# A change to a kernel

A Trainium2 kernel in raw Bass. Each change is traced through the code before it is run; then its result is given, and at the end why.

## The inputs

The reference program's inputs, by name, type and shape:

~~~text
x: float32 [8, 256, 128]
ctx_1024: float32 [8, 1601, 128]
mask_BxS2_bf0: bool [8, 1601]
g_xattn: float32 [1]
g_ffn: float32 [1]
L0_xattn_Wq: float32 [128, 1024]
L0_xattn_bq: float32 [1024]
L0_xattn_Wk: float32 [128, 1024]
L0_xattn_bk: float32 [1024]
L0_xattn_Wv: float32 [128, 1024]
L0_xattn_bv: float32 [1024]
L0_xattn_Wo: float32 [1024, 128]
L0_xattn_bo: float32 [128]
L0_ffn_W1: float32 [8, 128, 512]
L0_ffn_b1: float32 [8, 512]
L0_ffn_W2: float32 [8, 512, 128]
L0_ffn_b2: float32 [8, 128]
L0_ffn_Wr: float32 [128, 8]
L0_ffn_br: float32 [8]
~~~

## The kernel

This version passes the check below. Parts that the changes do not touch are left out, as marked.

~~~python
import concourse.bass as bass
from concourse import mybir
from contextlib import ExitStack
fp32 = mybir.dt.float32
bf16 = mybir.dt.bfloat16
i32 = mybir.dt.int32
u8 = mybir.dt.uint8
ALU = mybir.AluOpType
ACT = mybir.ActivationFunctionType
AX = mybir.AxisListType
P = 128
B, S, D = 8, 256, 128
SK = 1601
H, DK = 16, 64
E, F = 8, 512
QT = S // P
NT = B * QT
PAIRS = H // 2
FC = F // P
W3 = 3 * P
AHEAD = 3
SUMS = 2
SLOTS = 8
TSLOTS = 4
SCALE = DK ** -0.5
MASKED = -1e30 / SCALE
# ... lines 27 to 30 left out
FULL = SK // P
CAP = B * S + (QT + 1) * P
PADS = QT + 1
PADROW = E * CAP
ROW = 2 * D + 1
MT = (B * S + E * (P - 1)) // P
RING = 8
EARLY = ((B - 1) * S - E * (P - 1) + P - 1) // P
# ... lines 39 to 42 left out
NOBODY = 1 << 20
class Count:
    def __init__(self, engine, sem):
        self.engine, self.sem, self.base, self.n = engine, sem, 0, 0
    def up(self, instruction):
        instruction.then_inc(self.sem, 1)
        self.n += 1
    def wait(self):
        self.engine.wait_ge(self.sem, self.base + self.n)
    def enter(self, turn, each):
        self.fixed, self.base, self.n, self.each = self.base + self.n, self.base + self.n + turn * each, 0, each
    def leave(self, turns):
        assert self.n == self.each, (self.n, self.each)
        self.base, self.n = self.fixed + turns * self.each, 0
def settle(engine):
    engine.nop(nofuse=True)
def wait(engine, sem, value):
    if not isinstance(value, int) or value > 0:
        engine.wait_ge(sem, value)
def flamingo_layer(nc, x, ctx_in, mask, g_attn, g_ffn, wq, bq, wk, bk, wv, bv, wo, bo, w1, b1, w2, b2, wr, br, out):
    ctx = ExitStack()
    with ctx:
# ... lines 65 to 68 left out
        def sem(name):
            return ctx.enter_context(nc.semaphore(name))
        sorted_rows = nc.dram_tensor("sorted_rows", (PADROW + P, ROW), fp32, kind="Internal").ap()
        x_nat = sb("x_nat", [P, NT, D])
        ctx_nat = sb("ctx_nat", [P, NT, D])
        x_norm = sb("x_norm", [P, QT, D])
        ctx_now = sb("ctx_now", [P, QT, D])
        in_T = sb("in_T", [P, 2 * S])
        xT, cT = in_T[:, 0:S], in_T[:, S:2 * S]
        q_T = sb("q_T", [P, PAIRS, S])
        k_T = sb("k_T", [P, PAIRS, S])
        v_nat = sb("v_nat", [P, QT, H * DK])
        o_T = sb("o_T", [P, PAIRS, S])
# ... lines 82 to 90 left out
        mask_all = sb("mask_all", [P, B, S], u8)
        mask_rows = sb("mask_rows", [B, S], u8)
        mask_f = sb("mask_f", [B, S])
        blind = sb("blind", [B, S])
# ... lines 95 to 98 left out
        wq_s = sb("wq_s", [P, H * DK])
        wk_s = sb("wk_s", [P, H * DK])
        wv_s = sb("wv_s", [P, H * DK])
# ... lines 102 to 108 left out
        NB = 3 * PAIRS + E * FC
        bias_rows = sb("bias_rows", [NB, P])
        bias_T = sb("bias_T", [P, NB])
        relu_b1 = sb("relu_b1", [P, E, FC])
        relu_col = sb("relu_col", [P, E, FC, E])
        others_p = sb("others_p", [P, E])
        ones_f = sb("ones_f", [P, E])
# ... lines 116 to 121 left out
        ident = sb("ident", [P, P])
        before = sb("before", [P, P], bf16)
# ... lines 124 to 126 left out
        ctx_buf = sb("ctx_buf", [P, FULL + 1, D])
# ... lines 128 to 142 left out
        rows = sb("rows", [P, QT, ROW])
        token_ids = sb("token_ids", [P, NT], i32)
        x2_T = sb("x2_T", [P, S])
# ... lines 146 to 153 left out
        slot_i = sb("slot_i", [P, QT], i32)
        iota_i = sb("iota_i", [P, 64], i32)
# ... lines 156 to 158 left out
        pad_rows = sb("pad_rows", [P, PADS, ROW])
# ... lines 160 to 173 left out
        tile_expert = sb("tile_expert", [1, NTILES], i32)
        tile_row = sb("tile_row", [1, NTILES], i32)
        pad_at = sb("pad_at", [1, E], i32)
# ... lines 177 to 179 left out
        sel = sb("sel", [E, E, P])
        rest_all = sb("rest_all", [P, E, D])
        tile_in = sb("tile_in", [P, RING, ROW])
# ... lines 183 to 188 left out
        ps_s = [pb("ps_s0"), pb("ps_s1")]
# ... lines 190 to 197 left out
        ps_wvo, ps_blind = ps_w[:, 0:D], ps_w[:, S:S + QT * B]
        ps_mean, ps_y = ps_w[:, 0:P], ps_w[:, P:P + D]
        kv_banks, q_banks = [ps_t[0], ps_t[1], ps_o], [ps_q, ps_kv, ps_w]
        ps_x = ps_s
        ps_h = ps_t
        ps_out = [ps_o, ps_kv]
        ps_c = ps_kv[0:E, 0:D]
        ps_rest = ps_kv[0:E, D:2 * D]
# ... lines 206 to 212 stand in the diff
        tails_zero = sem("tails_zero")
        pool_chain, dve_chain = sem("pool_chain"), sem("dve_chain")
        biasT_done, biasT_ready = sem("biasT_done"), sem("biasT_ready")
        tg_ready, tgbo_ready = sem("tg_ready"), sem("tgbo_ready")
        xnorm_ready, ctxnow_ready = sem("xnorm_ready"), sem("ctxnow_ready")
        inT_done, inT_ready = sem("inT_done"), sem("inT_ready")
        first_cT_done, first_cT_ready = sem("first_cT_done"), sem("first_cT_ready")
# ... lines 220 to 225 stand in the diff
        pv_done, oT_kept = sem("pv_done"), sem("oT_kept")
        wo_done, x2_ready = sem("wo_done"), sem("x2_ready")
        residual_ready = sem("residual_ready")
        rows_ready, x2T_done, x2T_kept = sem("rows_ready"), sem("x2T_done"), sem("x2T_kept")
        logits_done, choice_ready, rank_done, slots_ready = (sem("logits_done"), sem("choice_ready"),
                                                             sem("rank_done"), sem("slots_ready"))
        scattered = sem("scattered")
# ... lines 233 to 249 left out
        out_stored = [sem(f"out_stored{r}") for r in range(RING)]
        block = ctx.enter_context(nc.Block())
        @block.sync
        def _(sp):
            x_v = x.rearrange("b (t p) d -> p b t d", p=P)
            c_v = ctx_in[:, 0:S, :].rearrange("b (t p) d -> p b t d", p=P)
            x_d = x_nat[:, :, :].rearrange("p (b t) d -> p b t d", t=QT)
# ... lines 257 to 270 stand in the diff
            sp.dma_start(bo_all[:, :], bo.partition_broadcast(P)).then_inc(ld_small, 16)
            sp.dma_start(br_all[:, :], br.partition_broadcast(P)).then_inc(ld_small, 16)
            sp.dma_start(wr_s[:, :], wr).then_inc(ld_small, 16)
            sp.dma_start(x_nat[:, QT:NT, :], x[1:B].rearrange("b (t p) d -> p (b t) d", p=P)).then_inc(ld_x[1], 16)
            for b in range(1, B):
                sp.dma_start(c_d[:, b], c_v[:, b]).then_inc(ld_c[1], 16)
            sp.dma_start(wo_s[:, :, :], wo.rearrange("(c p) d -> p c d", p=P)).then_inc(ld_wo, 16)
            sp.wait_ge(tails_zero, 1)
            sp.dma_start(ctx_buf[:, 0:FULL], ctx_in[0, 0:FULL * P, :].rearrange("(p j) d -> p j d", p=P)
                         ).then_inc(ld_ctx, 16)
            sp.dma_start(ctx_buf[0:TAIL, FULL], ctx_in[0, FULL * P:SK, :]).then_inc(ld_ctx, 16)
# ... lines 282 to 285 left out
            with sp.Fori(1, B) as b:
                sp.wait_ge(ctx_sum_ready, b)
                sp.dma_start(ctx_buf[:, 0:FULL], ctx_in[bass.ds(b, 1), 0:FULL * P, :].rearrange(
                    "o (p j) d -> p (o j) d", p=P)).then_inc(ld_ctx, 16)
                sp.dma_start(ctx_buf[0:TAIL, FULL:FULL + 1], ctx_in[bass.ds(b, 1), FULL * P:SK, :].rearrange(
                    "o p d -> p o d")).then_inc(ld_ctx, 16)
            sp.wait_ge(const_ready, CONSTS)
            sp.dma_start(sorted_rows[PADROW:PADROW + P, :], pad_rows[:, 0, :]).then_inc(padded, 16)
            sp.wait_ge(pad_ready, 1)
            for e in range(SP_PADS):
                at = sp.value_load(pad_at[0:1, e:e + 1], min_val=0, max_val=PADROW - PADS * P)
                sp.dma_start(sorted_rows[bass.ds(at, PADS * P), :].rearrange("(p t) n -> p t n", p=P),
                             pad_rows[:, :, :]).then_inc(padded, 16)
# ... lines 299 to 316 left out
        def _(pool):
            g = nc.gpsimd
            n = Count(pool, pool_chain)
            n.up(g.memset(ident[:, :], 0.0))
            n.wait()
            g.affine_select(out=ident[:, :], in_=ident[:, :], compare_op=ALU.not_equal, fill=1.0, base=0,
                            pattern=[[-1, P]], channel_multiplier=1).then_inc(ident_ready, 1)
            n.up(g.memset(causal[:, :], 0.0))
# ... lines 325 to 331 stand in the diff
                                fill=MASKED, base=0, pattern=[[-1, P]], channel_multiplier=1
                                ).then_inc(const_ready, 1)
            g.affine_select(out=before[:, :], in_=ones_b[:, :], compare_op=ALU.is_gt, fill=0.0, base=0,
                            pattern=[[1, P]], channel_multiplier=-1).then_inc(const_ready, 1)
            g.memset(mean_w[:, :], 1.0 / SK).then_inc(const_ready, 1)
            g.memset(ones_r[:, :], 1.0).then_inc(const_ready, 1)
            g.memset(relu_b1[:, :, :], 0.0).then_inc(const_ready, 1)
# ... lines 339 to 347 stand in the diff
            g.tensor_scalar(tile_f[:, :], iota_i[0:1, 0:NTILES], 1.0, None, ALU.mult).then_inc(const_ready, 1)
            g.tensor_scalar(steps_f[:, :], iota_i[0:1, 0:B * QT], float(P), None, ALU.mult
# ... lines 350 to 361 stand in the diff
                    settle(pool)
                for t, (lo, hi) in enumerate(((0, P), (P, W3))):
                    g.tensor_scalar(prob[:, slot, lo:hi], prob[:, slot, lo:hi], row_inv[:, slot, t:t + 1], 1.0,
                                    ALU.mult, ALU.mult).then_inc(prob_ready, 1)
            def sum_context(b):
                pool.wait_ge(ld_ctx, 32 * b + 32)
                g.tensor_tensor(ctx_buf[:, 0:6, :], ctx_buf[:, 0:6, :], ctx_buf[:, 6:12, :], ALU.add
                                ).then_inc(half_summed, 1)
                pool.wait_ge(half_summed, b + 1)
                g.tensor_tensor(ctx_buf[:, 9:12, :], ctx_buf[:, 0:3, :], ctx_buf[:, 3:6, :], ALU.add
                                ).then_inc(csum_ready, 1)
            def residual_of(b):
                wait(pool, x2_ready, 2 * b)
                pool.wait_ge(ld_x[1], 16)
                pool.wait_ge(y_kept, b + 1)
                g.tensor_tensor(residual[:, :, :], x_nat[:, bass.ds(b * QT, QT), :],
                                tg_bo[:, None, :].to_broadcast([P, QT, D]), ALU.add).then_inc(base_ready, 1)
# ... lines 379 to 383 left out
                g.tensor_tensor(residual[:, :, :], residual[:, :, :], blind_y[:, :, :], ALU.add
# ... lines 385 to 392 left out
            def batch(b, first=False, last=False):
                for j in range(PAIRS):
                    if not (last and j >= PAIRS - SUMS):
                        for h in range(2):
                            normalise(8 * b + j + SUMS, h, (2 * (j + SUMS) + h) % SLOTS)
# ... lines 398 to 408 left out
            for j in range(SUMS):
# ... lines 410 to 419 left out
            for e in range(SP_PADS, E):
                at = pool.value_load(pad_at[0:1, e:e + 1], min_val=0, max_val=PADROW - PADS * P)
                pool.dma_start(sorted_rows[bass.ds(at, PADS * P), :].rearrange("(p t) n -> p t n", p=P),
                               pad_rows[:, :, :]).then_inc(pool_padded, 16)
            out_rows = out.rearrange("b s d -> (b s) d")
            def store(tile, r):
                pool.wait_ge(out_ready, tile + 1)
                settle(pool)
                g.indirect_dma_start(
                    out=out_rows, out_offset=bass.IndirectOffsetOnAxis(
                        ap=tile_in[:, r, 2 * D:ROW].bitcast(i32), axis=0),
                    in_=tile_out[:, r, :], in_offset=None, bounds_check=B * S - 1, oob_is_err=False
# ... lines 432 to 443 left out
        def _(act):
            s = nc.scalar
            def context_now(b):
                act.wait_ge(ld_c[1], 16 * (B - 1))
                wait(act, inT_done, b)
                s.activation(ctx_now[:, :, :], ctx_nat[:, bass.ds(b * QT, QT), :], ACT.Copy
                             ).then_inc(ctxnow_ready, 1)
            def keep_inT(b):
                act.wait_ge(inT_done, b + 1)
                s.activation(in_T[:, :], ps_q[:, :], ACT.Copy).then_inc(inT_ready, 1)
            def keep_q(p, j, bank=ps_q):
                act.wait_ge(q_done, p + 1)
                s.activation(q_T[:, j, :], bank[:, 0:S], ACT.Identity,
                             bias=bias_T[:, j:j + 1]).then_inc(q_act, 1)
            def keep_kv(p, j, bank=ps_kv):
                act.wait_ge(kv_done, p + 1)
                s.activation(k_T[:, j, :], bank[:, 0:S], ACT.Identity,
                             bias=bias_T[:, PAIRS + j:PAIRS + j + 1]).then_inc(k_kept, 1)
                s.activation(v_nat[:, :, j * P:(j + 1) * P],
                             bank[:, S:2 * S].rearrange("p (t n) -> p t n", t=QT), ACT.Copy).then_inc(v_kept, 1)
            def keep_oT(b, p, j):
                act.wait_ge(pv_done, p + 1)
                wait(act, wo_done, b)
                s.activation(o_T[:, j, :], ps_o[:, 0:S], ACT.Identity,
                             bias=bias_T[:, 2 * PAIRS + j:2 * PAIRS + j + 1]).then_inc(oT_kept, 1)
            def exponential(p, h, slot):
                head = 2 * p + h
                act.wait_ge(max_ready, 2 * head + 2)
                wait(act, probT_done, head + 1 - SLOTS)
                for t, (lo, hi) in enumerate(((0, P), (P, W3))):
                    s.activation(prob[:, slot, lo:hi], masked[:, slot % 2, lo:hi], ACT.Exp,
                                 bias=neg_max[:, slot, t:t + 1], scale=-1.0,
                                 accum_out=row_sum[:, slot, t:t + 1]).then_inc(exp_done, 1)
            def keep_wvT(half):
                act.wait_ge(wvT_done, half + 1)
                s.activation(wv_T[:, half * (PAIRS // 2):(half + 1) * (PAIRS // 2), :],
# ... lines 480 to 492 left out
            def keep_x2T(b):
                act.wait_ge(x2T_done, b + 1)
                s.activation(x2_T[:, :], ps_w[:, S:2 * S], ACT.Copy).then_inc(x2T_kept, 1)
            def batch(b, first=False, last=False):
                for j in range(PAIRS):
# ... lines 498 to 501 left out
                    if not (last and j >= PAIRS - AHEAD):
                        for h in range(2):
                            exponential(8 * b + j + AHEAD, h, (2 * (j + AHEAD) + h) % SLOTS)
                    if not last:
                        if j > 0:
                            if Q_ON_ACT(j - 1):
                                keep_q(8 * (b + 1) + j - 1, j - 1)
# ... lines 509 to 518 left out
                    if last and j == REST_AT + 1:
                        keep_rest(0)
                        keep_rest(1)
                    if j == 0 and not last:
                        keep_inT(b + 1)
                if not last:
                    keep_kv(8 * (b + 1) + 7, 7)
            def keep_rest(half):
# ... lines 527 to 532 stand in the diff
            s.activation(bias_T[:, :], ps_w[:, 0:NB], ACT.Copy).then_inc(biasT_ready, 1)
            act.wait_ge(biasT_ready, 1)
            for j in range(PAIRS):
                if j == X_AT:
# ... lines 537 to 550 stand in the diff
            batch(B - 1, last=True)
            def keep_tileT(tile, r):
                act.wait_ge(tileT_done, tile + 1)
                s.activation(tile_T[:, r % 2, :], ps_x[r % 2][:, 0:P], ACT.Copy).then_inc(tileT_kept, 1)
            def keep_hidden(tile, r):
                act.wait_ge(h_done, tile + 1)
                for c in range(FC):
                    s.activation(hidden[:, r % 2, c * P:(c + 1) * P], ps_h[r % 2][:, c * P:(c + 1) * P], ACT.Relu,
# ... lines 559 to 588 left out
        def _(dve):
            v = nc.vector
            n = Count(dve, dve_chain)
            def inverse_root_step(step, a, y, t, final):
                n.wait()
                if step == 0:
                    n.up(v.tensor_scalar(y.bitcast(i32), a.bitcast(i32), -0.5, RS_MAGIC, ALU.mult, ALU.add))
# ... lines 596 to 599 left out
                else:
                    n.up(v.scalar_tensor_tensor(out=final if step == 9 else y, in0=t, scalar=1.5, in1=y,
                                                op0=ALU.add, op1=ALU.mult))
            def norm_stats(b):
                for t in range(b * QT, (b + 1) * QT):
                    n.up(v.bn_stats(stats[:, t, :], x_nat[:, t, :]))
            def norm_sums(b):
                n.wait()
                for t in range(b * QT, (b + 1) * QT):
                    n.up(v.bn_aggr(mv[:, t, :], stats[:, t, :]))
            def norm_scales(lo, hi, step):
                if step == 0:
                    n.wait()
                    n.up(v.tensor_scalar(rs_a[:, lo:hi], mv[:, lo:hi, 1], EPS, None, ALU.add))
                elif step < 11:
                    inverse_root_step(step - 1, rs_a[:, lo:hi], rs_y[:, lo:hi], rs_t[:, lo:hi], rstd[:, lo:hi])
                else:
                    n.wait()
                    n.up(v.scalar_tensor_tensor(out=nmr[:, lo:hi], in0=mv[:, lo:hi, 0], scalar=-1.0,
                                                in1=rstd[:, lo:hi], op0=ALU.mult, op1=ALU.mult))
            def normalise_x(b):
                wait(dve, inT_done, b)
                for t in range(QT):
                    i = b * QT + t
                    v.tensor_scalar(x_norm[:, t, :], x_nat[:, bass.ds(i, 1), :], rstd[:, bass.ds(i, 1)],
                                    nmr[:, bass.ds(i, 1)], ALU.mult, ALU.add).then_inc(xnorm_ready, 1)
            def mask_of(b):
                for lo, hi, keys in ((0, P, P), (P, W3, S)):
                    n.up(v.scalar_tensor_tensor(out=mask_now[:, lo:hi], in0=mask_all[:, bass.ds(b, 1), 0:keys],
                                                scalar=MASKED, in1=causal[:, lo:hi], op0=ALU.mult, op1=ALU.add))
                n.wait()
            def maximum(p, h, slot):
                head = 2 * p + h
                dve.wait_ge(scores_done, p + 1)
                wait(dve, exp_done, 2 * (head - 1))
                settle(dve)
                for t, (lo, hi) in enumerate(((0, P), (P, W3))):
                    v.tensor_tensor_reduce(out=masked[:, slot % 2, lo:hi], in0=ps_s[slot % 2][:, lo:hi],
                                           in1=mask_now[:, lo:hi], scale=-SCALE, scalar=FLOOR, op0=ALU.add,
                                           op1=ALU.min, accum_out=neg_max[:, slot, t:t + 1]).then_inc(max_ready, 1)
            def fix_sums(p, slot):
                dve.wait_ge(exp_done, 4 * p + 4)
                n.up(v.tensor_scalar(row_fix[:, slot:slot + 2, :], row_sum[:, slot:slot + 2, :], 1e-30, None,
                                     ALU.max))
            def invert_sums(p, slot):
                wait(dve, prob_ready, 4 * (p + 1) - 2 * SLOTS)
                n.wait()
                v.reciprocal(row_inv[:, slot:slot + 2, :], row_fix[:, slot:slot + 2, :]).then_inc(inv_ready, 1)
# ... lines 648 to 652 left out
            def keep_q(p, j, bank=ps_q):
                dve.wait_ge(q_done, p + 1)
                v.tensor_scalar(q_T[:, j, :], bank[:, 0:S], bias_T[:, j:j + 1], None, ALU.add).then_inc(q_dve, 1)
            def second_norm(b, step, bank=ps_w):
                a, y, t_ = rs_a[:, 0:QT], rs_y[:, 0:QT], rs_t[:, 0:QT]
                if step == 0:
# ... lines 659 to 661 left out
                    for t in range(QT):
                        v.scalar_tensor_tensor(out=rows[:, t, 0:D], in0=bank[:, t * D:(t + 1) * D],
                                               scalar=tg[:, 0:1], in1=residual[:, t, :], op0=ALU.mult, op1=ALU.add
                                               ).then_inc(x2_ready, 1)
                    n.up(v.tensor_copy(rows[:, :, 2 * D].bitcast(i32), token_ids[:, bass.ds(b * QT, QT)]))
# ... lines 667 to 675 left out
                elif step == 3:
                    n.wait()
                    n.up(v.tensor_scalar(a, mv2[:, :, 1], EPS, None, ALU.add))
                elif step < 14:
                    inverse_root_step(step - 4, a, y, t_, rstd2[:, :])
# ... lines 681 to 684 left out
                elif step == 15:
                    n.wait()
                    for t in range(QT):
                        v.tensor_scalar(rows[:, t, D:2 * D], rows[:, t, 0:D], rstd2[:, t:t + 1], nmr2[:, t:t + 1],
                                        ALU.mult, ALU.add).then_inc(rows_ready, 1)
            def choose(b, step):
                number = e_less[:, None, :].to_broadcast([P, QT, E])
                if step == 0:
                    dve.wait_ge(logits_done, b + 1)
                    n.up(v.tensor_tensor(logits[:, :, :], ps_lg, br_all[:, None, :].to_broadcast([P, QT, E]), ALU.add))
# ... lines 695 to 712 left out
            def place(b, step):
                if step == 0:
                    dve.wait_ge(rank_done, b + 1)
                    n.wait()
                    n.up(v.tensor_tensor(rank[:, :, :], ps_rk, next_row[:, None, :].to_broadcast([P, QT, E]), ALU.add))
                elif step == 1:
                    n.wait()
                    n.up(v.tensor_tensor(rank[:, :, :], rank[:, :, :], choice[:, :, :], ALU.mult))
                    n.up(v.tensor_tensor(next_row[:, :], next_row[:, :], ps_ct, ALU.add))
# ... lines 722 to 727 left out
            def sum_context(b):
                dve.wait_ge(csum_ready, b + 1)
                wait(dve, mean_done, b)
                v.reduce_sum(ctx_sum[:, :], ctx_buf[:, 9:13, :].rearrange("p j d -> p d j"), AX.X
                             ).then_inc(ctx_sum_ready, 1)
            def bias_columns(step):
                b1_T = bias_T[:, 3 * PAIRS:NB].rearrange("p (e c) -> p e c", e=E)
# ... lines 735 to 741 left out
            def tiles_so_far(extra):
                n.up(v.scalar_tensor_tensor(out=count_1[:, :], in0=next_row[0:1, :], scalar=float(extra),
                                            in1=region[0:1, :], op0=ALU.add, op1=ALU.subtract))
# ... lines 745 to 761 left out
            def first_rows(k0, k1):
                n.up(v.scalar_tensor_tensor(out=tab_f[:, 1, k0:k1], in0=tile_f[:, 0:k1 - k0], scalar=float(P),
                                            in1=tab_f[:, 1, k0:k1], op0=ALU.mult, op1=ALU.add))
            def early_table(step):
# ... lines 766 to 769 left out
                elif step == 1:
                    n.up(v.tensor_tensor_scan(tiles_to[:, :], ones_r[0:1, 0:E], tiles_e[:, :], 0.0, ALU.mult, ALU.add))
                    n.up(v.tensor_scalar(jump[:, :], tiles_e[:, :], -float(P), float(CAP), ALU.mult, ALU.add))
# ... lines 773 to 775 left out
                elif step == 3:
                    jumps_of(0, EARLY)
                    n.up(v.tensor_scalar(before_e[:, :], before_e[:, :], float(EARLY), None, ALU.add))
# ... lines 779 to 786 left out
                elif step == 6:
                    n.up(v.tensor_scalar(tile_row[:, 0:EARLY], tab_f[:, 1, 0:EARLY], float(PADROW), None, ALU.min))
                    n.up(v.tensor_scalar(jump_late[:, :], jump_late[:, :], float(P), float(CAP), ALU.mult, ALU.add))
                elif step == 7:
                    v.engine_nop().then_inc(early_table_ready, 1)
            def late_table(step):
# ... lines 793 to 797 left out
                elif step == 2:
                    n.up(v.tensor_tensor_scan(tiles_to[:, :], ones_r[0:1, 0:E], tiles_e[:, :], 0.0, ALU.mult, ALU.add))
                    n.up(v.scalar_tensor_tensor(out=jump[:, :], in0=tiles_e[:, :], scalar=-float(P),
                                                in1=jump_late[:, :], op0=ALU.mult, op1=ALU.add))
# ... lines 802 to 809 left out
                elif step == 7:
                    n.up(v.tensor_scalar(tile_row[:, EARLY:NTILES], tab_f[:, 1, EARLY:NTILES], start_late[0:1, 0:1],
                                         float(PADROW), ALU.add, ALU.min))
                elif step == 8:
                    v.engine_nop().then_inc(table_ready, 1)
            def between(b, j, at, first, last):
                here = 6 * j + at
                if first:
                    if here < 3 * (B - 2):
                        if here % 3 == 1:
                            norm_stats(2 + here // 3)
                        if here % 3 == 2:
                            norm_sums(2 + here // 3)
                    if 20 <= here < 32:
                        norm_scales(2 * QT, NT, here - 20)
# ... lines 825 to 839 left out
                if last and here == 36:
                    dve.wait_ge(empty_done, 1)
                    v.tensor_tensor(empty[:, :], ps_c, b2_s[:, :], ALU.add).then_inc(empty_kept, 1)
                if last and here == 41:
                    dve.wait_ge(rest_done, 1)
                    v.tensor_tensor(rest[:, :], ps_rest, b2_s[:, :], ALU.add).then_inc(rest_ready, 1)
# ... lines 846 to 848 left out
            def batch(b, first=False, last=False):
                for j in range(PAIRS):
                    p = 8 * b + j
                    ahead = not (last and j >= PAIRS - AHEAD)
                    if j == 0 and not last:
                        normalise_x(b + 1)
                    if not (last and j >= PAIRS - SUMS):
                        fix_sums(p + SUMS, 2 * (j + SUMS) % SLOTS)
                        invert_sums(p + SUMS, 2 * (j + SUMS) % SLOTS)
                    for h in range(2):
                        if ahead:
                            maximum(p + AHEAD, h, (2 * (j + AHEAD) + h) % SLOTS)
# ... lines 861 to 865 left out
                    if not last and j > 0 and not Q_ON_ACT(j - 1):
                        keep_q(8 * (b + 1) + j - 1, j - 1)
                    between(b, j, 4, first, last)
                    between(b, j, 5, first, last)
                    if j == PAIRS - AHEAD - 1 and not last:
                        dve.wait_ge(max_ready, 4 * 8 * (b + 1))
# ... lines 872 to 877 left out
                                                 ).then_inc(blind_ready, 1)
                if not last:
                    keep_q(8 * (b + 1) + 7, 7)
            dve.wait_ge(ld_x[0], 16)
            norm_stats(0)
            norm_sums(0)
            for step in range(12):
# ... lines 885 to 915 stand in the diff
            dve.wait_ge(const_ready, CONSTS)
            with dve.Fori(1, B - 1) as b:
                n.enter(b - 1, PER_BATCH)
                batch(b)
                n.leave(B - 2)
            batch(B - 1, last=True)
            def weights_of(tile, r, part):
# ... lines 923 to 929 left out
            def rest_to(tile, r, turn):
                dve.wait_ge(tile_loaded[r], 16 * turn + 16)
                v.scalar_tensor_tensor(out=tile_in[:, r, 0:D], in0=rest_all[:, bass.ds(expert, 1), :],
                                       scalar=tg[:, 1:2], in1=tile_in[:, r, 0:D], op0=ALU.mult, op1=ALU.add
                                       ).then_inc(based, 1)
            def finish(tile, r):
                dve.wait_ge(y2_done, tile + 1)
                dve.wait_ge(based, tile + 1)
                v.scalar_tensor_tensor(out=tile_out[:, r, :], in0=ps_out[r % 2][:, 0:D], scalar=tg[:, 1:2],
                                       in1=tile_in[:, r, 0:D], op0=ALU.mult, op1=ALU.add).then_inc(out_ready, 1)
# ... lines 940 to 989 left out
            for tile in range(MT - 2, MT):
                finish(tile, tile % RING)
        @block.tensor
        def _(pe):
            t_ = nc.tensor
            def mm(out_, lhsT, rhs, start=True, stop=True, loose=False):
                return t_.matmul(out_, lhsT, rhs, start=start, stop=stop, skip_group_check=loose)
# ... lines 997 to 1026 stand in the diff
                last.then_inc(kv_done, 1)
            def project_kv(b, j):
                p = 8 * b + j
                pe.wait_ge(k_kept, p)
                pe.wait_ge(v_kept, p)
                keys_and_values(j, ps_kv)
# ... lines 1033 to 1046 stand in the diff
                        mine = slice(h * DK, (h + 1) * DK)
                        last = mm(ps_s[h][:, t * P:t * S + (t + 1) * P - t * P], q_T[mine, j, t * P:(t + 1) * P],
                                  k_T[mine, j, 0:(t + 1) * P])
                last.then_inc(scores_done, 1)
            def transpose_probs(p, h, slot):
                head = 2 * p + h
                pe.wait_ge(prob_ready, 2 * head + 2)
                wait(pe, probT_kept, head - 1)
                for i in range(3):
                    last = t_.transpose(ps_t[slot % 2][:, i * P:(i + 1) * P], prob[:, slot, i * P:(i + 1) * P],
                                        ident[:, :])
                last.then_inc(probT_done, 1)
            def values(p, j):
# ... lines 1060 to 1062 left out
                for t in range(QT):
                    for h in range(2):
                        slot = (2 * j + h) % TSLOTS
                        last = mm(ps_o[h * DK:(h + 1) * DK, t * P:S],
                                  v_nat[:, t, (2 * j + h) * DK:(2 * j + h + 1) * DK],
                                  prob_T[:, slot, t * S:t * S + S - t * P], start=t == 0, stop=t == QT - 1)
# ... lines 1069 to 1079 left out
            def norm_transposes(b, upto):
                pe.wait_ge(rows_ready, 2 * b + 2)
                wait(pe, y_kept, upto)
                for t in range(QT):
                    last = t_.transpose(ps_w[:, S + t * P:S + (t + 1) * P], rows[:, t, D:2 * D], ident[:, :])
# ... lines 1085 to 1097 left out
            def wv_transposes(half):
                wait(pe, wvT_kept, half)
                for i in range(PAIRS // 2):
                    c = half * (PAIRS // 2) + i
                    last = t_.transpose(ps_w[:, i * P:(i + 1) * P], wv_s[:, c * P:(c + 1) * P], ident[:, :])
                last.then_inc(wvT_done, 1)
            def wv_through_wo():
                pe.wait_ge(wvT_kept, 2)
                pe.wait_ge(ld_wo, 16)
# ... lines 1107 to 1109 left out
                for t in range(QT):
                    last = t_.transpose(ps_blind[:, t * B:(t + 1) * B], blind[:, t * P:(t + 1) * P], ident[0:B, 0:B])
                last.then_inc(wvo_done, 1)
            def mean_of(b):
                pe.wait_ge(ctx_sum_ready, b + 1)
                wait(pe, x2_ready, 2 * b)
                mm(ps_mean, ctx_sum[:, :], mean_w[:, :]).then_inc(mean_done, 1)
            def mean_through_wvo(b):
                pe.wait_ge(mean_kept, b + 1)
                mm(ps_y, ctx_mean[:, :], wvo[:, :]).then_inc(y_done, 1)
# ... lines 1120 to 1127 stand in the diff
                              start=c + t == 0, stop=c == PAIRS - 1, loose=True)
                if c == PAIRS - 1:
                    last.then_inc(wo_done, 1)
            def rest_product():
                pe.wait_ge(empty_kept, 1)
                mm(ps_rest, others_p[0:E, :], empty[:, :]).then_inc(rest_done, 1)
            def rest_everywhere():
                pe.wait_ge(rest_ready, 1)
                pe.wait_ge(slots_ready, B - 1)
                for half in range(2):
                    for i in range(E // 2):
                        last = mm(ps_all[half][:, i * D:(i + 1) * D], sel[:, half * (E // 2) + i, :], rest[:, :])
# ... lines 1140 to 1151 left out
            def batch(b, first=False, last=False):
                for j in range(PAIRS):
                    p = 8 * b + j
                    if not (last and j >= PAIRS - AHEAD):
                        scores(p + AHEAD, (j + AHEAD) % PAIRS, b + (j + AHEAD) // PAIRS)
# ... lines 1157 to 1175 left out
                    if last:
                        for e in EMPTY_AT.get(j, ()):
# ... lines 1178 to 1199 left out
                    project_q(b + 1, 7)
                    project_kv(b + 1, 7)
            pe.wait_ge(ident_ready, 1)
            pe.wait_ge(ld_c[0], 16)
            for t in range(QT):
                last = t_.transpose(ps_s[0][:, t * P:(t + 1) * P], ctx_nat[:, t, :], ident[:, :])
            last.then_inc(first_cT_done, 1)
# ... lines 1207 to 1226 stand in the diff
                transpose_probs(0, h, h)
            batch(0, first=True)
            pe.wait_ge(ld_small, 16 * 5)
            with pe.Fori(1, B - 1) as b:
                batch(b)
            batch(B - 1, last=True)
            def tile_transpose(tile, r, turn):
                pe.wait_ge(tile_loaded[r], 16 * turn + 16)
                wait(pe, tileT_kept, tile - 1)
                t_.transpose(ps_x[r % 2][:, 0:P], tile_in[:, r, D:2 * D], ident[:, :]).then_inc(tileT_done, 1)
# ... lines 1237 to 1274 left out
                    first_product(tile, (EARLY + r) % RING)
                    tile_transpose(tile + 1, (EARLY + r + 1) % RING, i + (EARLY + r + 1) // RING)
                    pe.wait_ge(w2_ready, tile)
                    second_product(tile - 1, (EARLY + r - 1) % RING)
            pe.wait_ge(w2_ready, MT)
            second_product(MT - 1, (MT - 1) % RING)
def Q_ON_ACT(j):
# ... lines 1282 to 1288 stand in the diff
_INS = ['x', 'ctx_1024', 'mask_BxS2_bf0', 'g_xattn', 'g_ffn', 'L0_xattn_Wq', 'L0_xattn_bq', 'L0_xattn_Wk', 'L0_xattn_bk',
        'L0_xattn_Wv', 'L0_xattn_bv', 'L0_xattn_Wo', 'L0_xattn_bo', 'L0_ffn_W1', 'L0_ffn_b1', 'L0_ffn_W2', 'L0_ffn_b2',
        'L0_ffn_Wr', 'L0_ffn_br']
def kernel(**inputs):
    import numpy as np
    import concourse.bacc as bacc
    from concourse.bass_utils import run_bass_kernel_spmd
# ... lines 1296 to 1301 left out
    result = nc.dram_tensor("out_0", (B, S, D), fp32, kind="ExternalOutput").ap()
# ... lines 1303 to 1305 left out
~~~

## The check

Each version is built for the chip and then run in the instruction-level simulator with its race detector on. The run must end, and the outputs must be finite and agree with the reference within bounds. A version can fail by a data race, a semaphore race, a deadlock, NaN or inf, wrong values, a read of memory that it has not written, or a refusal by the build. The simulator fills memory that was never written with NaN and refuses most reads of bytes that still belong to an earlier tile.

## Change 1, to the kernel above

~~~diff
--- before.py
+++ after.py
@@ -206,7 +206,8 @@
         ps_all = [ps_kv, ps_w]
         ld_x = [sem(f"ld_x{b}") for b in range(2)]
         ld_c = [sem(f"ld_c{b}") for b in range(2)]
-        ld_wq, ld_wk, ld_wv, ld_wo = sem("ld_wq"), sem("ld_wk"), sem("ld_wv"), sem("ld_wo")
+        ld_wq, ld_wk, ld_wv = ([sem(f"ld_w{n}{half}") for half in range(2)] for n in "qkv")
+        ld_wo, ld_mask0 = sem("ld_wo"), sem("ld_mask0")
         ld_bias, ld_small, ld_mask, ld_ffn = sem("ld_bias"), sem("ld_small"), sem("ld_mask"), sem("ld_ffn")
         ld_ctx = sem("ld_ctx")
         ident_ready, const_ready = sem("ident_ready"), sem("const_ready")
@@ -220,6 +221,7 @@
         q_done, kv_done = sem("q_done"), sem("kv_done")
         k_kept, v_kept = sem("k_kept"), sem("v_kept")
         q_act, q_dve = sem("q_act"), sem("q_dve")
+        q_first = sem("q_first")
         scores_done, max_ready, exp_done = sem("scores_done"), sem("max_ready"), sem("exp_done")
         inv_ready, prob_ready = sem("inv_ready"), sem("prob_ready")
         probT_done, probT_kept = sem("probT_done"), sem("probT_kept")
@@ -257,14 +259,14 @@
             c_d = ctx_nat[:, :, :].rearrange("p (b t) d -> p b t d", t=QT)
             sp.dma_start(x_d[:, 0], x_v[:, 0]).then_inc(ld_x[0], 16)
             sp.dma_start(c_d[:, 0], c_v[:, 0]).then_inc(ld_c[0], 16)
-            sp.dma_start(wk_s[:, :], wk).then_inc(ld_wk, 16)
-            for i, (b_, n) in enumerate(((bq, PAIRS), (bk, PAIRS), (bv, PAIRS))):
-                sp.dma_start(bias_rows[i * PAIRS:i * PAIRS + n, :],
-                             b_.rearrange("(n p) -> n p", p=P)).then_inc(ld_bias, 16)
-            sp.dma_start(bias_rows[3 * PAIRS:NB, :], b1.rearrange("e (c p) -> (e c) p", p=P)).then_inc(ld_bias, 16)
-            sp.dma_start(wv_s[:, :], wv).then_inc(ld_wv, 16)
-            sp.dma_start(wq_s[:, :], wq).then_inc(ld_wq, 16)
-            sp.dma_start(mask_all[:, :, :], mask[:, 0:S].partition_broadcast(P)).then_inc(ld_mask, 16)
+            for half in range(2):
+                cols = slice(half * H * DK // 2, (half + 1) * H * DK // 2)
+                sp.dma_start(wk_s[:, cols], wk[:, cols]).then_inc(ld_wk[half], 16)
+                sp.dma_start(wv_s[:, cols], wv[:, cols]).then_inc(ld_wv[half], 16)
+                sp.dma_start(wq_s[:, cols], wq[:, cols]).then_inc(ld_wq[half], 16)
+                if half == 0:
+                    sp.dma_start(mask_all[:, 0, :], mask[0:1, 0:S].partition_broadcast(P)).then_inc(ld_mask0, 16)
+            sp.dma_start(mask_all[:, 1:B, :], mask[1:B, 0:S].partition_broadcast(P)).then_inc(ld_mask, 16)
             sp.dma_start(mask_rows[:, :], mask[:, 0:S]).then_inc(ld_mask, 16)
             sp.dma_start(gates[:, 0:1], g_attn.partition_broadcast(P)).then_inc(ld_small, 16)
             sp.dma_start(gates[:, 1:2], g_ffn.partition_broadcast(P)).then_inc(ld_small, 16)
@@ -325,7 +327,6 @@
             n.up(g.memset(ones_b[:, :], 1.0))
             n.up(g.memset(ones_f[:, :], 1.0))
             n.up(g.memset(eye[:, :, :], 0.0))
-            n.up(g.memset(sel[:, :, :], 0.0))
             n.wait()
             for c0 in (0, 2 * P):
                 g.affine_select(out=causal[:, c0:c0 + P], in_=causal[:, c0:c0 + P], compare_op=ALU.is_ge,
@@ -339,9 +340,7 @@
             n.up(g.iota(iota_i[:, :], pattern=[[1, 64]], base=0, channel_multiplier=0))
             g.iota(token_ids[:, :], pattern=[[P, NT]], base=0, channel_multiplier=1).then_inc(const_ready, 1)
             g.memset(early_e[:, :], 0.0).then_inc(const_ready, 1)
-            n.up(g.memset(pad_rows[:, :, :], 0.0))
             n.wait()
-            g.memset(pad_rows[:, :, 2 * D:ROW].bitcast(i32), NOBODY).then_inc(const_ready, 1)
             g.tensor_scalar(e_less[:, :], iota_i[:, 0:E], -1000.0, None, ALU.add).then_inc(const_ready, 1)
             g.tensor_scalar(region[:, :], iota_i[:, 0:E], float(CAP), None, ALU.mult).then_inc(const_ready, 1)
             g.tensor_scalar(next_row[:, :], iota_i[:, 0:E], float(CAP), None, ALU.mult).then_inc(const_ready, 1)
@@ -350,12 +349,17 @@
                             ).then_inc(const_ready, 1)
             g.affine_select(out=eye[:, :, :], in_=eye[:, :, :], compare_op=ALU.not_equal, fill=1.0, base=0,
                             pattern=[[1, E], [-1, E]], channel_multiplier=0).then_inc(const_ready, 1)
+            g.affine_select(out=others_p[:, :], in_=ones_f[:, 0:E], compare_op=ALU.not_equal, fill=0.0, base=0,
+                            pattern=[[-1, E]], channel_multiplier=1).then_inc(const_ready, 1)
+            g.memset(ctx_buf[:, FULL, :], 0.0).then_inc(tails_zero, 1)
+            pool.wait_ge(max_ready, 1)
+            n.up(g.memset(sel[:, :, :], 0.0))
+            n.up(g.memset(pad_rows[:, :, :], 0.0))
+            n.wait()
             g.affine_select(out=sel[:, :, :], in_=sel[:, :, :], compare_op=ALU.not_equal,
                             fill=1.0, base=0, pattern=[[-1, E], [0, P]], channel_multiplier=1
                             ).then_inc(const_ready, 1)
-            g.affine_select(out=others_p[:, :], in_=ones_f[:, 0:E], compare_op=ALU.not_equal, fill=0.0, base=0,
-                            pattern=[[-1, E]], channel_multiplier=1).then_inc(const_ready, 1)
-            g.memset(ctx_buf[:, FULL, :], 0.0).then_inc(tails_zero, 1)
+            g.memset(pad_rows[:, :, 2 * D:ROW].bitcast(i32), NOBODY).then_inc(const_ready, 1)
             def normalise(p, h, slot):
                 if h == 0:
                     pool.wait_ge(inv_ready, p + 1)
@@ -527,6 +531,10 @@
                 act.wait_ge(rest_spread, half + 1)
                 s.activation(rest_all[:, half * (E // 2):(half + 1) * (E // 2), :],
                              ps_all[half][:, :].rearrange("p (e d) -> p e d", d=D), ACT.Copy).then_inc(rest_kept, 1)
+            for i, b_ in enumerate((bq, bk, bv)):
+                act.dma_start(bias_rows[i * PAIRS:(i + 1) * PAIRS, :],
+                              b_.rearrange("(n p) -> n p", p=P)).then_inc(ld_bias, 16)
+            act.dma_start(bias_rows[3 * PAIRS:NB, :], b1.rearrange("e (c p) -> (e c) p", p=P)).then_inc(ld_bias, 16)
             act.wait_ge(first_cT_done, 1)
             s.activation(cT, ps_s[0][:, 0:S], ACT.Copy).then_inc(first_cT_ready, 1)
             act.wait_ge(biasT_done, 1)
@@ -537,14 +545,11 @@
                     act.wait_ge(inT_done, 1)
                     s.activation(xT, ps_s[1][:, 0:S], ACT.Copy).then_inc(inT_ready, 1)
                 keep_kv(j, j, kv_banks[j % 3])
+                for ahead in EXP_AT.get(j, ()):
+                    for h in range(2):
+                        exponential(ahead, h, 2 * ahead + h)
             act.wait_ge(ld_small, 16 * 5)
             s.activation(tg[:, :], gates[:, :], ACT.Tanh).then_inc(tg_ready, 1)
-            for j in range(PAIRS):
-                if 3 <= j < 3 + AHEAD:
-                    for h in range(2):
-                        exponential(j - 3, h, 2 * (j - 3) + h)
-                if Q_ON_ACT(j):
-                    keep_q(j, j, q_banks[j % 3])
             batch(0, first=True)
             with act.Fori(1, B - 1) as b:
                 batch(b)
@@ -885,31 +890,43 @@
                 norm_scales(0, QT, step)
             n.wait()
             normalise_x(0)
-            dve.wait_ge(ld_mask, 16 * 2)
-            dve.wait_ge(const_ready, CONSTS)
+            dve.wait_ge(ld_mask0, 16)
+            dve.wait_ge(const_ready, 2)
             mask_of(0)
             dve.wait_ge(biasT_ready, 1)
-            for j in range(PAIRS):
-                if j > 2:
-                    norm_scales(QT, 2 * QT, 2 * j - 6)
-                if 3 <= j < 3 + AHEAD:
-                    for h in range(2):
-                        maximum(j - 3, h, 2 * (j - 3) + h)
-                if not Q_ON_ACT(j):
-                    keep_q(j, j, q_banks[j % 3])
-                if j > 2:
-                    norm_scales(QT, 2 * QT, 2 * j - 5)
-                if 4 <= j < 4 + SUMS:
-                    fix_sums(j - 4, 2 * (j - 4))
-                    invert_sums(j - 4, 2 * (j - 4))
-                if j == 1:
-                    dve.wait_ge(ld_x[1], 16)
-                    norm_stats(1)
-                if j == 2:
-                    norm_sums(1)
+            def first_q(j):
+                dve.wait_ge(q_done, j + 1)
+                v.tensor_scalar(q_T[:, j, :], q_banks[j % 3][:, 0:S], bias_T[:, j:j + 1], None, ALU.add
+                                ).then_inc(q_first, 1)
+            def first_maximum(p):
+                for h in range(2):
+                    maximum(p, h, 2 * p + h)
+            def first_sums(p):
+                fix_sums(p, 2 * p)
+                invert_sums(p, 2 * p)
+            first_q(0)
+            first_maximum(0)
+            first_q(1)
+            dve.wait_ge(ld_x[1], 16)
+            norm_stats(1)
+            first_q(2)
+            first_maximum(1)
+            first_sums(0)
+            first_q(3)
+            norm_sums(1)
+            norm_scales(QT, 2 * QT, 0)
+            norm_scales(QT, 2 * QT, 1)
+            first_maximum(2)
+            first_sums(1)
+            for j in range(4, PAIRS):
+                first_q(j)
+                norm_scales(QT, 2 * QT, 2 * j - 6)
+                norm_scales(QT, 2 * QT, 2 * j - 5)
             for h in range(2):
                 norm_scales(QT, 2 * QT, 10 + h)
                 keep_probT(0, h, h)
+            dve.wait_ge(ld_mask, 16 * 2)
+            dve.wait_ge(const_ready, CONSTS)
             n.wait()
             batch(0, first=True)
             dve.wait_ge(ld_small, 16 * 5)
@@ -997,30 +1014,34 @@
             def input_transposes(b):
                 pe.wait_ge(xnorm_ready, 2 * b + 2)
                 pe.wait_ge(ctxnow_ready, b)
-                pe.wait_ge(q_act, 4 * b)
-                pe.wait_ge(q_dve, 4 * b)
+                all_q_kept(b - 1)
                 for t in range(QT):
                     t_.transpose(ps_q[:, t * P:(t + 1) * P], x_norm[:, t, :], ident[:, :])
                 for t in range(QT):
                     last = t_.transpose(ps_q[:, S + t * P:S + (t + 1) * P], ctx_now[:, t, :], ident[:, :])
                 last.then_inc(inT_done, 1)
+            def all_q_kept(b):
+                if isinstance(b, int) and b == 0:
+                    pe.wait_ge(q_first, PAIRS)
+                else:
+                    pe.wait_ge(q_act, 4 * b)
+                    pe.wait_ge(q_dve, 4 * b)
             def q_kept(b, j):
                 if Q_ON_ACT(j):
-                    pe.wait_ge(q_act, 4 * b + j // 2 + 1)
+                    pe.wait_ge(q_act, 4 * (b - 1) + j // 2 + 1)
                 else:
-                    pe.wait_ge(q_dve, 4 * b + j // 2 + 1)
+                    pe.wait_ge(q_dve, 4 * (b - 1) + j // 2 + 1)
             def project_q(b, j):
                 if j == 0:
                     pe.wait_ge(inT_ready, b + 1)
-                    pe.wait_ge(q_act, 4 * b)
-                    pe.wait_ge(q_dve, 4 * b)
+                    all_q_kept(b - 1)
                 else:
                     q_kept(b, j - 1)
                 mm(ps_q[:, 0:S], wq_s[:, j * P:(j + 1) * P], xT).then_inc(q_done, 1)
             def keys_and_values(j, bank, first=False):
                 mm(bank[:, 0:S], wk_s[:, j * P:(j + 1) * P], cT)
                 if first:
-                    pe.wait_ge(ld_wv, 16)
+                    pe.wait_ge(ld_wv[j // (PAIRS // 2)], 16)
                 for t in range(QT):
                     last = mm(bank[:, S + t * P:S + (t + 1) * P], cT[:, t * P:(t + 1) * P],
                               wv_s[:, j * P:(j + 1) * P])
@@ -1033,14 +1054,20 @@
             def first_kv(j):
                 wait(pe, k_kept, j - 2)
                 wait(pe, v_kept, j - 2)
-                keys_and_values(j, kv_banks[j % 3], j == 0)
+                if j % (PAIRS // 2) == 0:
+                    pe.wait_ge(ld_wk[j // (PAIRS // 2)], 16)
+                keys_and_values(j, kv_banks[j % 3], j % (PAIRS // 2) == 0)
             def first_q(j):
-                if j > 2:
-                    q_kept(0, j - 3)
+                if j % (PAIRS // 2) == 0:
+                    pe.wait_ge(ld_wq[j // (PAIRS // 2)], 16)
+                wait(pe, q_first, j - 2)
                 mm(q_banks[j % 3][:, 0:S], wq_s[:, j * P:(j + 1) * P], xT).then_inc(q_done, 1)
             def scores(p, j, b):
                 pe.wait_ge(k_kept, p + 1)
-                q_kept(b, j)
+                if isinstance(b, int) and b == 0:
+                    pe.wait_ge(q_first, j + 1)
+                else:
+                    q_kept(b, j)
                 wait(pe, max_ready, 4 * p)
                 for t in range(QT):
                     for h in range(2):
@@ -1120,8 +1147,7 @@
             def last_projection(c):
                 b = B - 1
                 if c == 0:
-                    pe.wait_ge(q_act, 4 * B)
-                    pe.wait_ge(q_dve, 4 * B)
+                    all_q_kept(b)
                 pe.wait_ge(oT_kept, 8 * b + c + 1)
                 for t in range(QT):
                     last = mm(ps_q[:, t * P:(t + 1) * P], o_T[:, c, t * P:(t + 1) * P], wo_s[:, c, :],
@@ -1207,20 +1233,31 @@
             pe.wait_ge(ld_bias, 16 * 4)
             t_.transpose(ps_w[:, 0:NB], bias_rows[:, :], ident[0:NB, 0:NB]).then_inc(biasT_done, 1)
             pe.wait_ge(first_cT_ready, 1)
-            pe.wait_ge(ld_wk, 16)
-            for j in range(PAIRS):
-                if j == X_AT:
-                    pe.wait_ge(xnorm_ready, QT)
-                    for t in range(QT):
-                        last = t_.transpose(ps_s[1][:, t * P:(t + 1) * P], x_norm[:, t, :], ident[:, :])
-                    last.then_inc(inT_done, 1)
+            def first_inputs():
+                pe.wait_ge(xnorm_ready, QT)
+                for t in range(QT):
+                    last = t_.transpose(ps_s[1][:, t * P:(t + 1) * P], x_norm[:, t, :], ident[:, :])
+                last.then_inc(inT_done, 1)
+            for j in range(X_AT):
                 first_kv(j)
-            pe.wait_ge(ld_wq, 16)
+            first_inputs()
+            first_kv(X_AT)
             pe.wait_ge(inT_ready, 1)
-            for j in range(PAIRS):
+            first_q(0)
+            scores(0, 0, 0)
+            first_kv(3)
+            first_q(1)
+            first_kv(4)
+            first_q(2)
+            scores(1, 1, 0)
+            first_kv(5)
+            first_q(3)
+            first_kv(6)
+            first_q(4)
+            scores(2, 2, 0)
+            first_kv(7)
+            for j in range(5, PAIRS):
                 first_q(j)
-                if 2 <= j < 2 + AHEAD:
-                    scores(j - 2, j - 2, 0)
             pe.wait_ge(const_ready, CONSTS)
             pe.wait_ge(v_kept, PAIRS)
             for h in range(2):
@@ -1282,7 +1319,8 @@
     return j % 2 == 0
 EMPTY_AT = {0: (0, 1), 1: (2, 3), 2: (4,), 3: (5,), 4: (6,), 5: (7,)}
 REST_AT = 6
-X_AT = 3
+X_AT = 2
+EXP_AT = {3: (0,), 6: (1,), 7: (2,)}
 LN_AT = 1
 CONSTS = 17
 PER_BATCH = 37
~~~

### Trace

1. Hunks in order.
 - Semaphores: `ld_wq/ld_wk/ld_wv` become pairs; `ld_mask0` and `q_first` are new.
 - SP: half-column weight loads, row 0 of `mask_all` alone, then rows 1..7. The four bias loads move to the ACT queue.
 - Pool: `sel` and `pad_rows` fills move behind `pool.wait_ge(max_ready, 1)`; `others_p` and `tails_zero` move ahead of it.
 - ACT: `EXP_AT` puts exponentials into the kv loop; prologue `keep_q` goes; tanh comes after the loop.
 - DVE: all eight first q copies, with `first_maximum` and `first_sums` interleaved; the full mask and CONSTS waits move later.
 - PE: `all_q_kept`, rebased `q_kept`, interleaved prologue on banks `ps_t/ps_o`, `ps_q/ps_kv/ps_w`, `ps_s`.
 - `X_AT` 3 to 2.

2. Weights. `cols` is 0:512, then 512:1024. `first_kv(0)` waits `ld_wk[0]` and, through `first=True`, `ld_wv[0]`; `first_kv(4)` waits the second pair, covering columns from 4*128 = 512. `first_q(0)` and `first_q(4)` wait `ld_wq[0]` and `[1]`. One DMA owns each semaphore, so 16 means landed. Later whole-matrix readers on PE follow both waits.

3. Mask. `ld_mask` still gets two DMAs, matching `16 * 2`. `mask_of(0)` reads row 0 only, behind `ld_mask0` at 16; later rows are read in `batch`, after the moved wait. Could the shape be refused? By the old use, `mask[:, 0:S].partition_broadcast(P)` prepends P, so the new source is [128,1,256] against `mask_all[:, 0, :]`, [128,256]. Bytes and order agree; only a unit dimension differs. The Trainium skill does not say whether the builder compares ranks, so this stays open as a risk, not a finding.

4. Is `const_ready >= 2` the causal mask? The two-trip loop `for c0 in (0, 2 * P)` makes the first two increments, both on `causal`; `before`, `mean_w` and the rest follow on the same Pool queue. The middle columns come from the memset that Pool's `n.wait()` ordered before the loop. The Trainium skill says a Pool instruction completes only when all eight cores have, and each core takes instructions in turn, so the third increment cannot stand in for the second. It closes.

5. CONSTS. Increments on `sel`, the NOBODY memset and `others_p` are moved, not added or removed, so 17 holds. `n.up` for `sel` and `pad_rows` is followed by `n.wait()` before both the select and NOBODY. `others_p` reads `ones_f`, filled before the first `n.wait()`. Readers of `sel` (PE, `rest_everywhere`) and `pad_rows` (SP) sit behind CONSTS waits.

6. Does the `max_ready` wait close a cycle? The first maximum needs `const_ready` 2, `ld_mask0`, `biasT_ready`, q0 and scores 0. None needs CONSTS: PE waits CONSTS only after `first_q(7)`, DVE after `keep_probT`. `tails_zero` is now raised before Pool's wait, so SP's context load starts. No cycle.

7. Bias loads. ACT issues four DMAs to `bias_rows`, each adding 16 to `ld_bias`; PE waits 64. The rows are 0..23 and 24..55, NB = 24 + 32 = 56. Full coverage.

8. Prologue by hand. PE: kv0, kv1, inputs, kv2, q0, s0, kv3, q1, kv4, q2, s1, kv5, q3, kv6, q4, s2, kv7, q5..q7. ACT: cT, bias, kv0, kv1, xT, kv2, kv3, exp0, kv4, kv5, kv6, exp1, kv7, exp2. DVE: q0, max0, q1, stats, q2, max1, sums0, q3, max2, sums1, q4..q7.
 - s0: `k_kept` 1, `q_first` 1. Both `ps_s` banks are free through `first_cT_ready` and `inT_ready`.
 - exp0 comes after kv3, which PE issues after s0 with only `k_kept` 1. max0 needs no `exp_done`.
 - s1: `q_first` 2 and `max_ready` 4 come from DVE before its q2. max1 heads 2 and 3 need `exp_done` 2 and 4, both from exp0.
 - s2: `k_kept` 3, `q_first` 3, `max_ready` 8. max2 heads 4 and 5 need `exp_done` 6 and 8, from exp1, which follows kv6; PE issues kv6 before s2 on `k_kept` 4.
 - exp2 needs `max_ready` 12. The last trip q7 waits `q_first` 5. No wait looks forward.

9. PSUM reuse. kv(j) reuses bank j-3 and waits `k_kept`, `v_kept` >= j-2. q(j) waits `q_first` >= j-2, which covers the DVE read of j-3. q2 first overwrites `ps_w`, holding bias transposes; kv4 before it waited `k_kept` 2, and ACT waited `biasT_ready` before any kv copy.

10. Does moving sums1 ahead of q4..q7 expose `ps_w`, `ps_kv` or `ps_q` in batch 0? `input_transposes(1)` and `project_q(1, 0)` wait `q_first` 8. `transpose_probs(1, 0, ...)` waits `probT_kept` 1, and DVE's `keep_probT(0, ...)` follows all first q copies. `scores(4)` needs `max_ready` 16, also after them. The place of `wv_transposes` in `batch` is left out; any place from j = 1 on is covered.

11. Counters. With q 0 counted on `q_first`, batch 1 brings `q_act` and `q_dve` from 0 to 4. `q_kept(1, j)` waits j//2+1; even j is ACT, odd is DVE. `all_q_kept(b)` at 4*b: the first loop trip b=1 asks 4 before inputs of batch 2; `last_projection` asks 28 = 7*4, the number made. In batch 0, b is an int, so scores at j=0..4 use `q_first` 4..8 and j=5..7 use `q_kept(1, 0..2)`. Register values take the else branch; `b - 1` on a loop value is already used by `n.enter(b - 1, ...)`.

12. DVE chain and tables. `norm_scales` runs 0,1, then 2..9 for j=4..7, then 10,11: all twelve in order, each step opening with `n.wait()`. `norm_sums(1)` follows `norm_stats(1)` behind `ld_x[1]`. `PER_BATCH` counts only the loop body, unchanged. Tanh still precedes `batch(0)` on ACT behind `ld_small`, so consumers of `tg_ready` merely start later.

13. Weighing. No printed line yields a certain fault. The riskiest new access is PE's reuse of the q banks under the new `q_first` order; `wait(pe, q_first, j - 2)` and `pe.wait_ge(q_first, PAIRS)` close it. What remains is the unit dimension in the row-0 mask DMA, which a builder could refuse, and the unseen order inside batch 0. The forecast is a pass.

Verdict before the run: it passes the check (chance of passing: 74 in 100).

### Result

The version passed the check. It also gave the right result on a Trainium2 chip.

## Why change 1 passed

A near version failed with a semaphore race:

~~~text
SemaphoreRace: PE (I-3645) waits for semaphore $105 ld_wk >= 16, which can be met by SP (I-54) (incremented it to 16) and also by SP (I-58) (incremented it to 32): on hardware the wait may pass after either.
~~~

From that version to this one:

~~~diff
--- before.py
+++ after.py
@@ -207,5 +207,6 @@
         ld_x = [sem(f"ld_x{b}") for b in range(2)]
         ld_c = [sem(f"ld_c{b}") for b in range(2)]
-        ld_wq, ld_wk, ld_wv, ld_wo = sem("ld_wq"), sem("ld_wk"), sem("ld_wv"), sem("ld_wo")
+        ld_wq, ld_wk, ld_wv = ([sem(f"ld_w{n}{half}") for half in range(2)] for n in "qkv")
+        ld_wo, ld_mask0 = sem("ld_wo"), sem("ld_mask0")
         ld_bias, ld_small, ld_mask, ld_ffn = sem("ld_bias"), sem("ld_small"), sem("ld_mask"), sem("ld_ffn")
         ld_ctx = sem("ld_ctx")
@@ -261,9 +262,9 @@
             for half in range(2):
                 cols = slice(half * H * DK // 2, (half + 1) * H * DK // 2)
-                sp.dma_start(wk_s[:, cols], wk[:, cols]).then_inc(ld_wk, 16)
-                sp.dma_start(wv_s[:, cols], wv[:, cols]).then_inc(ld_wv, 16)
-                sp.dma_start(wq_s[:, cols], wq[:, cols]).then_inc(ld_wq, 16)
+                sp.dma_start(wk_s[:, cols], wk[:, cols]).then_inc(ld_wk[half], 16)
+                sp.dma_start(wv_s[:, cols], wv[:, cols]).then_inc(ld_wv[half], 16)
+                sp.dma_start(wq_s[:, cols], wq[:, cols]).then_inc(ld_wq[half], 16)
                 if half == 0:
-                    sp.dma_start(mask_all[:, 0, :], mask[0:1, 0:S].partition_broadcast(P)).then_inc(ld_mask, 16)
+                    sp.dma_start(mask_all[:, 0, :], mask[0:1, 0:S].partition_broadcast(P)).then_inc(ld_mask0, 16)
             sp.dma_start(mask_all[:, 1:B, :], mask[1:B, 0:S].partition_broadcast(P)).then_inc(ld_mask, 16)
             sp.dma_start(mask_rows[:, :], mask[:, 0:S]).then_inc(ld_mask, 16)
@@ -890,5 +891,5 @@
             n.wait()
             normalise_x(0)
-            dve.wait_ge(ld_mask, 16)
+            dve.wait_ge(ld_mask0, 16)
             dve.wait_ge(const_ready, 2)
             mask_of(0)
@@ -925,5 +926,5 @@
                 norm_scales(QT, 2 * QT, 10 + h)
                 keep_probT(0, h, h)
-            dve.wait_ge(ld_mask, 16 * 3)
+            dve.wait_ge(ld_mask, 16 * 2)
             dve.wait_ge(const_ready, CONSTS)
             n.wait()
@@ -1041,5 +1042,5 @@
                 mm(bank[:, 0:S], wk_s[:, j * P:(j + 1) * P], cT)
                 if first:
-                    pe.wait_ge(ld_wv, 16 + 16 * (j // (PAIRS // 2)))
+                    pe.wait_ge(ld_wv[j // (PAIRS // 2)], 16)
                 for t in range(QT):
                     last = mm(bank[:, S + t * P:S + (t + 1) * P], cT[:, t * P:(t + 1) * P],
@@ -1055,9 +1056,9 @@
                 wait(pe, v_kept, j - 2)
                 if j % (PAIRS // 2) == 0:
-                    pe.wait_ge(ld_wk, 16 + 16 * (j // (PAIRS // 2)))
+                    pe.wait_ge(ld_wk[j // (PAIRS // 2)], 16)
                 keys_and_values(j, kv_banks[j % 3], j % (PAIRS // 2) == 0)
             def first_q(j):
                 if j % (PAIRS // 2) == 0:
-                    pe.wait_ge(ld_wq, 16 + 16 * (j // (PAIRS // 2)))
+                    pe.wait_ge(ld_wq[j // (PAIRS // 2)], 16)
                 wait(pe, q_first, j - 2)
                 mm(q_banks[j % 3][:, 0:S], wq_s[:, j * P:(j + 1) * P], xT).then_inc(q_done, 1)
~~~

The easiest place to break is the split of each weight load into two column halves. `first_kv(0)` must know that columns 0:512 of `wk_s` have landed while the load of 512:1024 is already issued. In the near version both halves raised one `ld_wk`. The message says PE's `ld_wk >= 16` can be met by SP I-54 or by I-58. These are likely half 0 and half 1: the code issues wk, wv, wq, the mask row, then wk again, four instructions apart.

The rule behind the message, for loads that each add 16 as here, is that an increment which the wait did not count must be ordered after the wait or after the increments that it counted. The DMA skill page gives the hardware side: up to 16 engines finish independently, and two DMAs in flight on one semaphore can fill the count before the first has landed. The same queue does not order their writes.

Here `.then_inc(ld_wk[half], 16)` gives each half its own semaphore, and `pe.wait_ge(ld_wk[j // (PAIRS // 2)], 16)` waits for the right one at j = 0 and j = 4. `ld_wv` and `ld_wq` are split the same way, and row 0 of the mask has `ld_mask0`. The near version's `ld_mask, 16` among three loads had the same shape, though the message stops at `ld_wk`. `ld_mask, 16 * 2` stays sound because it waits for both remaining loads. The near version on a chip: not run.

The trace in hindsight. Step 5 slips in a detail: Pool's first `n.wait()` follows the `ident` memset, and `ones_f` is filled before the next one, ahead of the causal loop, so its order still holds. Step 5 also leaves out Pool's own DMA reads of `pad_rows`. Step 2 decides it: "One DMA owns each semaphore, so 16 means landed" is exactly what the near version lacked, and j = 4 does start at column 512. Step 13 instead ranked the q banks as the riskiest access; the recount of steps 8 and 9 holds (`q_first` 5 before q7, `exp_done` 8 from exp1), but the known failure lay in the loads.

The pass settles step 3's open doubt for this build: the unit dimension in the row 0 mask load is accepted. Step 10 rested partly on the left-out place of `wv_transposes` inside `batch`; the run met no conflict there. The chip's right result is separate evidence from the simulator pass.

To carry over. When one DMA is split so that a consumer can start on the first part, check that a wait for less than the total has a semaphore raised by that part alone, or that the other parts' increments are ordered after the wait or after the increments that it counts; a semaphore shared by loads is sound only when the wait counts every load on it that is ordered neither after the wait nor after the loads that it counts.
